# A change to a kernel

A Trainium2 kernel in Tile for eight cores. Each change is traced through the code before it is run; then its result is given, and at the end why.

## The inputs

From the reference program:

~~~python
kernel_name = 'mk_sandwich_d1_jaxref_r4_185ccd'
_drawn_inputs = setup_float32
def setup_float32(seed: int=0):
    np.random.seed(seed)
    _w = jnp.asarray
    def _L0_attn_setup():
        import jax, jax.numpy as jnp
        import numpy as np
        EMBED = 1024
        HEADS = 16
        HEAD_DIM = EMBED // HEADS
        ROT = 64
        B, S = (1, 512)
        MASK_VAL = -1000000000.0
        def _rotate_every_two(x):
            r = jnp.stack((x[..., 1::2], x[..., ::2]), axis=-1)
            return r.reshape(x.shape)
        def _fixed_pos_embedding(seq_len, rot_dim):
            inv_freq = 1.0 / 10000.0 ** (jnp.arange(0, rot_dim, 2, dtype=jnp.float32) / rot_dim)
            t = jnp.arange(seq_len, dtype=jnp.float32)
            sinusoid = jnp.einsum('i,j->ij', t, inv_freq)
            return (jnp.sin(sinusoid), jnp.cos(sinusoid))
        def _apply_rotary(x, sin, cos):
            sin = jnp.repeat(sin[None, :, None, :], 2, axis=3)
            cos = jnp.repeat(cos[None, :, None, :], 2, axis=3)
            return x * cos + _rotate_every_two(x) * sin
        key = jax.random.key(0)
        ks = jax.random.split(key, 5)
        sc = 0.02
        return {'hidden_states': jax.random.normal(ks[0], (B, S, EMBED), jnp.float32), 'Wq': jax.random.normal(ks[1], (EMBED, EMBED), jnp.float32) * sc, 'Wk': jax.random.normal(ks[2], (EMBED, EMBED), jnp.float32) * sc, 'Wv': jax.random.normal(ks[3], (EMBED, EMBED), jnp.float32) * sc, 'Wo': jax.random.normal(ks[4], (EMBED, EMBED), jnp.float32) * sc}
    _L0_attn_in = _L0_attn_setup()
    def _L0_ffn_setup():
        import jax, jax.numpy as jnp
        import numpy as np
        ALPHA = 32
        R = 16
        SCALING = ALPHA / R
        key = jax.random.key(0)
        k1, k2, k3, k4 = jax.random.split(key, 4)
        B_, S, D = (4, 512, 1024)
        H, r, O = (8, R, 1024)
        x = jax.random.normal(k1, (B_, S, D), dtype=jnp.float32)
        A = jax.random.normal(k2, (H, r, D), dtype=jnp.float32) * 0.02
        Bm = jax.random.normal(k3, (H, O, r), dtype=jnp.float32) * 0.02
        Wr = jax.random.normal(k4, (H, D), dtype=jnp.float32) * 0.02
        br = jnp.zeros((H,), dtype=jnp.float32)
        return {'x': x, 'A': A, 'B': Bm, 'Wr': Wr, 'br': br}
    _L0_ffn_in = _L0_ffn_setup()
    _d = {'L0_attn_hidden_states': _L0_attn_in['hidden_states'], 'L0_attn_Wq': _L0_attn_in['Wq'], 'L0_attn_Wk': _L0_attn_in['Wk'], 'L0_attn_Wv': _L0_attn_in['Wv'], 'L0_attn_Wo': _L0_attn_in['Wo'], 'L0_ffn_A': _L0_ffn_in['A'], 'L0_ffn_B': _L0_ffn_in['B'], 'L0_ffn_Wr': _L0_ffn_in['Wr'], 'L0_ffn_br': _L0_ffn_in['br']}
    _x0 = _d['L0_attn_hidden_states']
    _d['L0_attn_hidden_states'] = jax.random.normal(jax.random.fold_in(jax.random.key(0), 1), (4, 512, 1024), dtype=_x0.dtype)
    del _x0
    return _d
def setup_float32(seed=0):
    import zlib
    import numpy as np
    out = dict(_drawn_inputs(seed))
    spreads = {'L0_ffn_br': (0.0, 0.1)}
    factors = {}
    for name, (base, spread) in spreads.items():
        noise = np.random.default_rng([zlib.crc32(name.encode()), seed]).standard_normal(out[name].shape)
        drawn = base * np.exp(spread * noise) if base else spread * noise
        out[name] = jnp.asarray(drawn.astype(out[name].dtype))
    for name, factor in factors.items():
        out[name] = (out[name] * factor).astype(out[name].dtype)
    return out
def setup_inputs():
    return {k: jnp.asarray(v).astype(jnp.bfloat16) for k, v in setup_float32(0).items()}
~~~

## The kernel

This version passes the check below.

~~~python
import numpy as np
import ml_dtypes
from concourse import bass, mybir
from concourse.libnrt import (
    PhysicalAddress,
    get_dma_mask_from_physical,
    logical_to_physical_core_id,
)
ACT = mybir.ActivationFunctionType
OP = mybir.AluOpType
AX = mybir.AxisListType
ET = mybir.EngineType
BF = mybir.dt.bfloat16
F32 = mybir.dt.float32
EPS = 1e-5
NEG = -1.0e30
def input_shard_spec():
    return {
        "L0_attn_hidden_states": (("core_a", "core_b"), None, None),
        "L0_attn_Wq": (None, "hbm"),
        "L0_attn_Wk": (None, "hbm"),
        "L0_attn_Wv": (None, "hbm"),
    }
def _rope_table():
    inv = (1.0 / 10000.0 ** (np.arange(0, 64, 2, dtype=np.float32) / 64)).astype(np.float32)
    ang = np.arange(512, dtype=np.float32)[:, None] * inv[None, :]
    s, c = np.sin(ang), np.cos(ang)
    tab = np.zeros((128, 512), np.float32)
    for p in range(128):
        i = (p % 64) // 2
        tab[p] = (c[:, i] + s[:, i]) if p % 2 == 0 else (c[:, i] - s[:, i])
    return 0.25 * tab
def _consts():
    eye = np.eye(128, dtype=np.float32)
    basis = np.zeros((128, 128), np.float32)
    for i in range(0, 128, 2):
        basis[i, i] = basis[i, i + 1] = basis[i + 1, i] = 1.0
        basis[i + 1, i + 1] = -1.0
    r = np.arange(64)
    half = np.where(r[None, :] <= r[:, None], 0.0, NEG)
    lhs0, lhs1 = np.zeros((64, 128)), np.zeros((64, 128))
    lhs0[r, r] = 1.0
    lhs1[r[:63], 64 + r[:63]] = 1.0
    lhs1[63, 0:64] = 1.0
    rhs1 = half.copy()
    rhs1[63] = NEG
    low = np.tile(np.concatenate([lhs0, lhs1, half, rhs1], axis=1), (2, 1))
    return np.concatenate([eye, basis, low], axis=1).astype(ml_dtypes.bfloat16)
def _perm():
    eye = np.eye(128, dtype=np.float32)
    return np.concatenate([eye, np.roll(eye, 64, axis=1)], axis=0).astype(ml_dtypes.bfloat16)
def _pair():
    q = np.arange(128)
    return np.where(q[:, None] % 64 == q[None, :] % 64, 0.5, 0.0).astype(np.float32)
def _route(arm, rank):
    ph = logical_to_physical_core_id(arm.logical - arm.logical % 8 + rank, arm.node_id_4)
    return dict(
        pid=PhysicalAddress.from_phys(ph).pnc,
        routing_id=arm.pa.rid,
        dma_engine_mask=get_dma_mask_from_physical(arm.pa.phys, ph),
    )
def _engines(arm, src, dst):
    base = arm.logical - arm.logical % 8
    ps = logical_to_physical_core_id(base + src, arm.node_id_4)
    pd = logical_to_physical_core_id(base + dst, arm.node_id_4)
    return bin(get_dma_mask_from_physical(ps, pd)).count("1")
def kernel(tc, ins, outs):
    nc = tc.nc
    out = outs[0].ap().flatten_outer_dims()
    consts_d = nc.inline_tensor(_consts())
    rope_d = nc.inline_tensor(_rope_table())
    perm_d = nc.inline_tensor(_perm())
    pair_d = nc.inline_tensor(_pair())
    drams = dict(consts=consts_d, rope=rope_d, perm=perm_d, pair=pair_d)
    with (
        tc.sbuf_pool(name="w", bufs=1) as w,
        tc.sbuf_pool(name="wk", bufs=2) as wk,
        tc.sbuf_pool(name="sm", bufs=4) as sm,
        tc.psum_pool(name="ps", bufs=1) as ps,
    ):
        arecv = [w.tile([128, 4, 64], BF, name=f"arecv{t}") for t in range(4)]
        recv = [w.tile([128, 8, 512], BF, name=f"recv{t}") for t in range(4)]
        with tc.collective(
            replica_groups=[list(range(8))],
            shared_outs=[t[:] for t in arecv + recv],
            sems=8,
        ) as cc:
            _Kernel(tc, nc, ins, out, drams, w, wk, sm, ps, arecv, recv, cc).order()
class _Kernel:
    def __init__(self, tc, nc, ins, out, drams, w, wk, sm, ps, arecv, recv, cc):
        self.tc, self.nc, self.ins, self.out, self.d = tc, nc, ins, out, drams
        self.w, self.wk, self.sm, self.ps = w, wk, sm, ps
        self.arecv, self.recv, self.cc = arecv, recv, cc
    def load(self):
        nc, w, ins = self.nc, self.w, self.ins
        x = ins["L0_attn_hidden_states"]
        pid = nc.sync.partition_id()
        h = pid % 2
        self.xt = xt = w.tile([128, 4, 1024], BF, name="xt")
        self.cst = cst = w.tile([128, 5, 128], BF, name="cst")
        self.wv = w.tile([128, 8, 512], BF, name="wv")
        self.wkk = w.tile([128, 8, 512], BF, name="wkk")
        self.wq = w.tile([128, 8, 512], BF, name="wq")
        self.wo = w.tile([128, 8, 1024], BF, name="wo")
        self.rope = w.tile([128, 512], F32, name="rope")
        self.perm = w.tile([128, 128], BF, name="perm")
        self.pair = w.tile([128, 128], F32, name="pair")
        self.xo = w.tile([128, 4, 512], BF, name="xo")
        self.bn = w.tile([128, 8, 128], BF, name="bn")
        self.an = w.tile([128, 1024], BF, name="an")
        self.wrn = w.tile([8, 1024], BF, name="wrn")
        self.brb = w.tile([128, 8], BF, name="brb")
        nc.scalar.preload_act_table_set("natural_log_exp_and_others")
        for t in range(2):
            nc.sync.dma_start(out=xt[:, t, :], in_=x[0, t * 128:(t + 1) * 128, :])
        nc.scalar.dma_start(out=cst[:], in_=self.d["consts"][:, :].rearrange("p (a c) -> p a c", a=5))
        v = ins["L0_attn_Wv"][:, :].rearrange("(k p) c -> p k c", p=128)
        for g in range(2):
            nc.sync.dma_start(out=self.wv[:, g * 4:(g + 1) * 4, :], in_=v[:, g * 4:(g + 1) * 4, :])
        for g in range(2):
            for tile, name in ((self.wkk, "L0_attn_Wk"), (self.wq, "L0_attn_Wq")):
                v = ins[name][:, :].rearrange("(k p) c -> p k c", p=128)
                nc.sync.dma_start(out=tile[:, :, g * 256:(g + 1) * 256], in_=v[:, :, g * 256:(g + 1) * 256])
            if g == 0:
                nc.sync.dma_start(out=self.rope[:], in_=self.d["rope"][:, :])
                for t in range(2, 4):
                    nc.sync.dma_start(out=xt[:, t, :], in_=x[0, t * 128:(t + 1) * 128, :])
        nc.sync.dma_start(out=self.an[:], in_=ins["L0_ffn_A"][:, :, :].rearrange("h r d -> (h r) d"))
        nc.sync.dma_start(out=self.wrn[:], in_=ins["L0_ffn_Wr"][:, :])
        nc.sync.dma_start(out=self.bn[:], in_=ins["L0_ffn_B"][:, :, :].rearrange("h (p i) r -> p h (i r)", p=128))
        nc.sync.dma_start(out=self.brb[:], in_=ins["L0_ffn_br"][:].unsqueeze(0).to_broadcast([128, 8]))
        nc.sync.dma_start(out=self.perm[:], in_=self.d["perm"][bass.ds(h * 128, 128), :])
        wod = ins["L0_attn_Wo"]
        for g in range(2):
            row = h * 512 if g == 0 else 512 - h * 512
            nc.sync.dma_start(
                out=self.wo[:, g * 4:(g + 1) * 4, :],
                in_=wod[bass.ds(row, 512), :].rearrange("(k p) c -> p k c", p=128),
            )
        nc.sync.dma_start(out=self.pair[:], in_=self.d["pair"][:, :])
        for t in range(4):
            for g in range(2):
                nc.sync.dma_start(out=self.xo[g * 64:(g + 1) * 64, t, :],
                                  in_=x[0, bass.ds(h * 64 + t * 128, 64), g * 512:(g + 1) * 512])
        self.ident, self.basis = cst[:, 0, :], cst[:, 1, :]
        self.eps = w.tile([128, 1], F32, name="eps")
        nc.gpsimd.memset(self.eps[:], EPS)
        self.leps = w.tile([128, 1], F32, name="leps")
        nc.gpsimd.memset(self.leps[:], float(np.log(EPS / 256.0)))
        self.vt = w.tile([128, 4, 512], BF, name="vt")
        self.xnT = w.tile([128, 8, 512], BF, name="xnT")
        self.kqT = w.tile([128, 4, 2, 512], BF, name="kqT")
    def bank(self, tag, shape, dt=F32, bufs=1):
        return self.ps.tile(shape, dt, name=tag, bufs=bufs)
    def wide(self, shape):
        self.turn += 1
        return self.bank("kq" if self.turn > 8 else ("kq", "y", "pp")[self.turn % 3], shape)
    def tr(self, shape):
        return self.ps.tile(shape, BF, name="tr")
    def rsqrt(self, v, scale, bias):
        nc = self.nc
        lg = self.sm.tile([128, 1], F32, name="lg")
        nc.scalar.activation(lg[:], v, ACT.Ln, bias=bias, scale=scale)
        rs = self.sm.tile([128, 1], F32, name="rs")
        nc.scalar.activation(rs[:], lg[:], ACT.Exp, scale=-0.5)
        return rs[:], lg[:]
    def ln_stats(self, t):
        nc, sm, xt = self.nc, self.sm, self.xt
        st = sm.tile([128, 2, 6], F32, name="st")
        for g in range(2):
            nc.vector.bn_stats(st[:, g, :], xt[:, t, g * 512:(g + 1) * 512])
        mv = sm.tile([128, 2], F32, name="mv")
        nc.vector.bn_aggr(mv[:], st[:])
        r, _ = self.rsqrt(mv[:, 1:2], 1.0, self.eps[:])
        xn = self.xn[t] = self.wk.tile([128, 1024], BF, name="xn", bufs=4)
        nc.vector.tensor_scalar(xn[:], xt[:, t, :], mv[:, 0:1], r, op0=OP.subtract, op1=OP.mult)
    def ln_flip(self, t):
        nc, xn = self.nc, self.xn[t]
        tr = self.tr([128, 8, 128])
        for c in range(8):
            nc.tensor.transpose(tr[:, c, :], xn[:, c * 128:(c + 1) * 128], self.ident)
        nc.vector.tensor_copy(self.xnT[:, :, t * 128:(t + 1) * 128], tr[:])
    def vproj(self, t):
        nc = self.nc
        p = self.wide([128, 512])
        for c in range(8):
            nc.tensor.matmul(p[:], self.xnT[:, c, t * 128:(t + 1) * 128], self.wv[:, c, :], start=c == 0, stop=c == 7)
        nc.scalar.copy(self.vt[:, t, :], p[:])
    def kq_mm(self, j, u):
        nc = self.nc
        p = self.wide([128, 2, 256])
        for i, wt in enumerate((self.wkk, self.wq)):
            for c in range(8):
                nc.tensor.matmul(p[:, i, :], wt[:, c, j * 128:(j + 1) * 128], self.xnT[:, c, u * 256:(u + 1) * 256],
                                 start=c == 0, stop=c == 7)
        raw = self.wk.tile([128, 2, 256], BF, name="kqraw")
        nc.scalar.copy(raw[:], p[:])
        self.kqp[j, u] = p, raw
    def kq_rot(self, j, u):
        nc = self.nc
        p, raw = self.kqp.pop((j, u))
        nc.tensor.matmul(p[:].rearrange("p a b -> p (a b)"), self.basis, raw[:].rearrange("p a b -> p (a b)"),
                         start=True, stop=True)
        nc.vector.tensor_tensor(self.kqT[:, j, :, u * 256:(u + 1) * 256], p[:],
                                self.rope[:, u * 256:(u + 1) * 256].unsqueeze(1).to_broadcast([128, 2, 256]),
                                op=OP.mult)
    def scores(self, t, j):
        nc, kqT = self.nc, self.kqT
        if j == 0:
            self.ssum[t] = self.w.tile([128, 8], F32, name=f"ssum{t}")
        nk = 128 * (t + 1)
        s = [self.bank("s", [128, 512], bufs=3) for _ in range(2)]
        for e in range(2):
            r = slice(64 * e, 64 * e + 64)
            nc.tensor.matmul(s[e][:, 0:nk], kqT[r, j, 1, t * 128:(t + 1) * 128], kqT[r, j, 0, 0:nk],
                             start=True, stop=False, skip_group_check=True)
        for half in range(2):
            for e in range(2):
                r = slice(64 * e, 64 * e + 64)
                c0 = nk - 128 + 64 * half
                nc.tensor.matmul(s[e][:, c0:c0 + 64], self.cst[r, 2 + half, :],
                                 self.cst[r, 4, half * 64:(half + 1) * 64], start=False, stop=True,
                                 skip_group_check=True)
        p = self.wk.tile([128, 2, 512], BF, name="p", bufs=3)
        for e in range(2):
            nm = self.sm.tile([128, 1], F32, name="nm")
            nc.vector.tensor_reduce(nm[:], s[e][:, 0:nk], axis=AX.X, op=OP.max, negate=True)
            nc.scalar.activation(p[:, e, 0:nk], s[e][:, 0:nk], ACT.Exp, bias=nm[:],
                                 accum_out=self.ssum[t][:, 2 * j + e:2 * j + e + 1])
        self.probs[t, j] = p
    def flip(self, t, j):
        nc = self.nc
        p = self.probs.pop((t, j))
        tr = self.tr([128, 2, 4, 128])
        for e in range(2):
            for k in range(t + 1):
                nc.tensor.transpose(tr[:, e, k, :], p[:, e, k * 128:(k + 1) * 128], self.ident)
        pT = self.wk.tile([128, 2, 4, 128], BF, name="pT", bufs=3)
        if t > 1 and j % 2:
            nc.scalar.copy(pT[:, :, 0:t + 1, :], tr[:, :, 0:t + 1, :])
        else:
            nc.vector.tensor_copy(pT[:, :, 0:t + 1, :], tr[:, :, 0:t + 1, :])
        self.flips[t, j] = pT
    def values(self, t, j):
        nc = self.nc
        if j == 0:
            self.otok[t] = self.w.tile([128, 8, 64], BF, name=f"otok{t}")
        av = self.bank("av", [128, 2, 64])
        pT = self.flips.pop((t, j))
        for e in range(2):
            hd = 2 * j + e
            for k in range(t + 1):
                nc.tensor.matmul(av[:, e, :], pT[:, e, k, :], self.vt[:, k, hd * 64:(hd + 1) * 64],
                                 start=k == 0, stop=k == t, skip_group_check=True)
        rec = self.sm.tile([128, 2, 1], F32, name="rec")
        nc.vector.reciprocal(rec[:, :, 0], self.ssum[t][:, 2 * j:2 * j + 2])
        nc.vector.tensor_tensor(self.otok[t][:, 2 * j:2 * j + 2, :], av[:], rec[:].to_broadcast([128, 2, 64]),
                                op=OP.mult)
    def attn_close(self, t):
        nc, w = self.nc, self.w
        otok = self.otok[t]
        ot = otok[:].rearrange("p h d -> p (h d)")
        p = self.ps.tile([128, 4, 128], F32, name="tr")
        for c in range(4):
            nc.tensor.matmul(p[:, c, :], ot[:, c * 128:(c + 1) * 128], self.perm[:], start=True, stop=True,
                             skip_group_check=True)
        asend = w.tile([128, 4, 64], BF, name=f"asend{t}")
        aown = w.tile([128, 4, 64], BF, name=f"aown{t}")
        nc.vector.tensor_copy(asend[:], p[:, :, 64:128])
        nc.scalar.copy(aown[:], p[:, :, 0:64])
        return asend, aown
    def wo_center(self):
        nc, w = self.nc, self.w
        sums = w.tile([128, 8], F32, name="wosum")
        nm = w.tile([128, 8], F32, name="womean")
        for c in range(8):
            junk = self.wk.tile([128, 1024], BF, name="junk")
            nc.scalar.activation(junk[:], self.wo[:, c, :], ACT.Copy, accum_out=sums[:, c:c + 1])
            nc.vector.tensor_scalar(nm[:, c:c + 1], sums[:, c:c + 1], 1.0 / 1024.0, None, op0=OP.mult)
            nc.vector.tensor_scalar(self.wo[:, c, :], self.wo[:, c, :], nm[:, c:c + 1], None, op0=OP.subtract)
            yield
    def prepare(self):
        nc, w = self.nc, self.w
        self.aw = aw = w.tile([128, 8, 136], BF, name="aw")
        self.bm = bm = w.tile([128, 1024], BF, name="bm")
        mus = []
        for n, src in ((128, self.an), (8, self.wrn)):
            sm_ = w.tile([n, 1], F32, name=f"asum{n}")
            junk = self.wk.tile([128, 1024], BF, name="junk")
            nc.scalar.activation(junk[0:n, :], src[:], ACT.Copy, accum_out=sm_[:])
            mu = w.tile([n, 1], F32, name=f"amu{n}")
            nc.vector.tensor_scalar(mu[:], sm_[:], 1.0 / 1024.0, None, op0=OP.mult)
            nc.vector.tensor_scalar(src[:], src[:], mu[:], None, op0=OP.subtract)
        bp = w.tile([128, 8, 8, 16], BF, name="bp")
        nc.gpsimd.tensor_copy(bp[:], self.bn[:].rearrange("p h (i r) -> p i h r", i=8))
        yield
        for n, src, col in ((128, self.an, 0), (8, self.wrn, 128)):
            tr = self.tr([128, 8, n])
            for c in range(8):
                nc.tensor.transpose(tr[:, c, :], src[:, c * 128:(c + 1) * 128], self.ident[0:n, 0:n])
            nc.vector.tensor_copy(aw[:, :, col:col + n], tr[:])
            yield
        mv = w.tile([128, 4, 2], F32, name="xomv")
        for t in range(4):
            st = self.sm.tile([128, 1, 6], F32, name="sto")
            nc.vector.bn_stats(st[:, 0, :], self.xo[:, t, :])
            nc.vector.bn_aggr(mv[:, t, :], st[:])
        yield
        p = self.bank("pp", [128, 8])
        nc.tensor.matmul(p[:], self.pair[:], mv[:].rearrange("p a b -> p (a b)"), start=True, stop=True)
        self.nmx = w.tile([128, 8], F32, name="nmx")
        nc.vector.tensor_scalar(self.nmx[:], p[:], -1.0, None, op0=OP.mult)
        tr = self.tr([128, 8, 128])
        for i in range(8):
            nc.tensor.transpose(tr[:, i, :], bp[:, i, :, :].rearrange("p h r -> p (h r)"), self.ident)
        bsum = w.tile([128, 1], F32, name="bsum")
        braw = w.tile([128, 8, 128], BF, name="braw")
        nc.scalar.activation(braw[:], tr[:], ACT.Copy, accum_out=bsum[:])
        bmu = w.tile([128, 1], F32, name="bmu")
        nc.vector.tensor_scalar(bmu[:], bsum[:], 1.0 / 1024.0, None, op0=OP.mult)
        nc.vector.tensor_scalar(bm[:].rearrange("q (p i) -> q i p", i=8), braw[:], bmu[:], None, op0=OP.subtract)
        yield
        yield
        tr = self.tr([128, 8, 128])
        for c in range(8):
            nc.tensor.transpose(tr[:, c, :], bm[:, c * 128:(c + 1) * 128], self.ident)
        bT = w.tile([128, 8, 128], BF, name="bT")
        nc.vector.tensor_copy(bT[:], tr[:])
        yield
        g = self.bank("pp", [128, 128])
        for c in range(8):
            nc.tensor.matmul(g[:], bT[:, c, :], bT[:, c, :], start=c == 0, stop=c == 7)
        self.gram = w.tile([128, 2, 128], BF, name="gram")
        nc.vector.tensor_copy(self.gram[:, 0, :], g[:])
        nc.vector.tensor_tensor(self.gram[:, 1, :], g[:], self.gram[:, 0, :], op=OP.subtract)
    def sumsq(self, src, bias, p):
        nc = self.nc
        sq = self.sm.tile([128, 1], F32, name="sq")
        junk = self.wk.tile([128, 512], BF, name="junk2")
        nc.scalar.activation(junk[:], src, ACT.Square, bias=bias, accum_out=sq[:])
        nc.tensor.matmul(p, self.pair[:], sq[:], start=True, stop=True, skip_group_check=True)
        return p
    def post(self, t, aown):
        nc, sm, wk = self.nc, self.sm, self.wk
        yt, pt = (("y", "pp"), ("y", "pp"), ("kq", "s"), ("s", "s"))[t]
        nb = 3 if yt == "s" else 1
        y = self.bank(yt, [128, 512], bufs=nb)[:]
        pp = self.bank(pt, [128, 512], bufs=3 if pt == "s" else 1)[:]
        for c in range(8):
            src = aown if c < 4 else self.arecv[t]
            for g in range(2):
                nc.tensor.matmul(y[g * 64:(g + 1) * 64, :], src[:, c % 4, :], self.wo[:, c, g * 512:(g + 1) * 512],
                                 start=c == 0, stop=c == 7, skip_group_check=True)
        yield
        v1 = self.sumsq(y, 0.0, pp[:, 0:1])
        r1, _ = self.rsqrt(v1, 1.0 / 512.0, self.eps[:])
        yield
        x1 = wk.tile([128, 512], BF, name="x1")
        nc.vector.scalar_tensor_tensor(x1[:], y, r1, self.xo[:, t, :], op0=OP.mult, op1=OP.add)
        tr = self.bank(yt, [128, 4, 128], BF, nb)
        for c in range(4):
            nc.tensor.transpose(tr[:, c, :], x1[:, c * 128:(c + 1) * 128], self.ident)
        x1T = wk.tile([128, 4, 128], BF, name="x1T")
        nc.vector.tensor_copy(x1T[:], tr[:])
        yield
        r2, l2 = self.rsqrt(self.sumsq(x1[:], self.nmx[:, 2 * t:2 * t + 1], pp[:, 1:2]), 1.0 / 512.0, self.eps[:])
        w2 = sm.tile([128, 1], F32, name="w2")
        nc.scalar.activation(w2[:], l2, ACT.Exp, bias=self.leps[:])
        lw = pp[:, 8:144]
        for c in range(8):
            for dup in range(2):
                nc.tensor.matmul(lw[dup * 64:(dup + 1) * 64, :], x1T[:, c % 4, (c // 4) * 64:(c // 4 + 1) * 64],
                                 self.aw[:, c, :], start=c == 0, stop=c == 7, skip_group_check=True)
        z = sm.tile([128, 8], F32, name="z")
        nc.vector.scalar_tensor_tensor(z[:], lw[:, 128:136], r2, self.brb[:], op0=OP.mult, op1=OP.add)
        nz = sm.tile([128, 1], F32, name="nz")
        nc.vector.tensor_reduce(nz[:], z[:], axis=AX.X, op=OP.max, negate=True)
        ez = sm.tile([128, 8, 1], F32, name="ez")
        sz = sm.tile([128, 1], F32, name="sz")
        nc.scalar.activation(ez[:, :, 0], z[:], ACT.Exp, bias=nz[:], accum_out=sz[:])
        lo = wk.tile([128, 8, 16], BF, name="lo")
        nc.vector.tensor_tensor(lo[:], lw[:, 0:128].rearrange("p (h r) -> p h r", h=8),
                                ez[:].to_broadcast([128, 8, 16]), op=OP.mult)
        lof = lo[:].rearrange("p h r -> p (h r)")
        e3 = sm.tile([128, 1], F32, name="e3")
        nc.gpsimd.tensor_scalar(e3[:], sz[:], sz[:], w2[:], op0=OP.mult, op1=OP.mult)
        yield
        trl = self.bank(yt, [128, 128], BF, nb)
        nc.tensor.transpose(trl[:], lof, self.ident)
        loT = wk.tile([128, 128], BF, name="loT")
        nc.vector.tensor_copy(loT[:], trl[:])
        yield
        u = pp[:, 144:272]
        for i in range(2):
            nc.tensor.matmul(u, loT[:], self.gram[:, i, :], start=i == 0, stop=i == 1, skip_group_check=True)
        f = self.bank(yt, [128, 512], bufs=nb)[:]
        for g in range(2):
            nc.tensor.matmul(f[g * 64:(g + 1) * 64, :], loT[:, g * 64:(g + 1) * 64], self.bm[:, g * 512:(g + 1) * 512],
                             start=True, stop=True, skip_group_check=True)
        junk = wk.tile([128, 128], F32, name="junk3")
        q = sm.tile([128, 1], F32, name="q")
        nc.vector.tensor_tensor_reduce(junk[:], u, lof, 1.0, 0.0, OP.mult, OP.add, q[:])
        r3, _ = self.rsqrt(q[:], 1.0 / 1024.0, e3[:])
        nc.vector.scalar_tensor_tensor(self.recv[t][:, 0, :], f, r3, x1[:], op0=OP.mult, op1=OP.add)
    def exchange(self, xt=None, asend=None, gts=()):
        nc, cc = self.nc, self.cc
        outv = self.out.rearrange("(b t h k) c -> t k b h c", b=4, t=4, h=2)
        for arm in self.tc.SwitchCoreId([ET.Pool, ET.SP, ET.Activation] if gts else [ET.Pool]):
            r = arm.logical % 8
            if asend is not None:
                cc.remote_dma(self.arecv[xt][:], asend[:], remote_sem=cc.sems[xt], **_route(arm, r ^ 1))
                cc.wait_inc(cc.sems[xt], _engines(arm, r ^ 1, r), acquire=[self.arecv[xt][:]])
            for gt in gts:
                rv = self.recv[gt]
                if r:
                    cc.remote_dma(rv[:, r, :], rv[:, 0, :], remote_sem=cc.sems[4 + gt], **_route(arm, 0))
                    continue
                cc.wait_inc(cc.sems[4 + gt], sum(_engines(arm, q, 0) for q in range(1, 8)), acquire=[rv[:, 1:8, :]])
                for n in range(4):
                    g, hh = n // 2, n % 2
                    eng = nc.scalar if g and gt == 3 else nc.sync
                    eng.dma_start(out=outv[gt, :, :, hh, g * 512:(g + 1) * 512],
                                  in_=rv[g * 64:(g + 1) * 64, hh::2, :])
    def warm(self, n):
        if not n:
            return
        d = self.bank("tr", [128, 512])
        for _ in range(n):
            self.nc.tensor.matmul(d[:], self.dummy[:, 0:128], self.dummy[:], start=True, stop=True,
                                  skip_group_check=True)
    def order(self):
        self.kqp, self.probs, self.flips, self.ssum, self.otok, self.alive, self.posts = {}, {}, {}, {}, {}, [], []
        self.turn, self.xn = 0, {}
        self.dummy = self.w.tile([128, 512], BF, name="dummy")
        self.nc.vector.memset(self.dummy[:], 0.0)
        self.load()
        with self.tc.manual_schedule(engines={ET.PE, ET.Activation}):
            self.first()
        self.rest()
    def first(self):
        self.warm(11)
        for t in range(2):
            self.ln_stats(t)
        for t in range(2):
            self.ln_flip(t)
        for t in range(2):
            self.vproj(t)
        self.kq_mm(0, 0)
        for t in range(2, 4):
            self.ln_stats(t)
        self.kq_mm(1, 0)
        self.kq_rot(0, 0)
        self.kq_mm(2, 0)
        self.kq_rot(1, 0)
        for n in range(7):
            self.step(n)
    def advance(self):
        for g in list(self.posts):
            if next(g, self) is self:
                self.posts.remove(g)
    def rest(self):
        for n in range(7, 19):
            self.step(n)
        with self.tc.manual_schedule(engines={ET.PE}):
            while len(self.posts) > 1:
                self.advance()
                self.warm(1)
            self.exchange(gts=[2])
            while self.posts:
                self.advance()
                self.warm(2)
        self.exchange(gts=[3])
    def fill(self, n):
        if n in (1, 2):
            self.ln_flip(n + 1)
            if n == 1:
                self.kq_rot(3, 0)
            self.vproj(n + 1)
        kq = {0: (3, 0), 4: (0, 1), 6: (1, 1), 8: (2, 1), 10: (3, 1)}.get(n)
        if kq:
            self.kq_mm(*kq)
        rot = {0: (2, 0), 5: (0, 1), 7: (1, 1), 9: (2, 1), 11: (3, 1)}.get(n)
        if rot:
            self.kq_rot(*rot)
        if n == 1:
            self.centering = self.wo_center()
            self.posts.append(self.prepare())
        if n >= 1:
            next(self.centering, None)
        for _ in range(1 if n < 8 or n > 14 else 2):
            self.advance()
    def step(self, n):
        its = [(0, 0), (0, 1), (0, 2), (0, 3), (1, 0), (1, 1), (1, 2), (1, 3), (2, 0), (2, 1), (3, 0), (2, 2), (2, 3),
               (3, 1), (3, 2), (3, 3)]
        if n < 16:
            self.scores(*its[n])
        if 2 <= n < 18:
            self.flip(*its[n - 2])
        self.fill(n)
        if n >= 3:
            t, j = its[n - 3]
            self.values(t, j)
            if j == 3:
                asend, aown = self.attn_close(t)
                self.exchange(t, asend, [t - 2] if t >= 2 else [])
                self.alive.append((t, aown))
        if self.alive and (not self.posts or self.alive[0][0] >= 2):
            self.posts.append(self.post(*self.alive.pop(0)))
~~~

## The check

Each version is built for the chip and then run in the instruction-level simulator with its race detector on. The run must end, and the outputs must be finite and agree with the reference within bounds. A version can fail by a data race, a semaphore race, a deadlock, NaN or inf, wrong values, a read of memory that it has not written, or a refusal by the build. The simulator fills memory that was never written with NaN and refuses most reads of bytes that still belong to an earlier tile. Tile gives a tile its slot at its first write; tiles of one tag take their slots in the order in which the code first writes them, while other ready work may be reordered; a deadlock over slots is found when the kernel is built. The race detector takes semaphore waits and drains, with what follows from them, as order. Queue order serves between TensorE's matmuls and transposes, except in the row-tile case below; on another engine it does not order a compute instruction's write after an earlier compute instruction's read, whatever the distance. It also counts as data races, when nothing orders them, two engines on one PSUM bank and 32-partition quadrant, reads included; two matmuls from different row tiles of one tiling mode into one bank and quadrant; and two Pool instructions in which different Q7 cores both read or both write the same 16 partitions, the cores being counted from each operand's start partition. A wait on an engine's compute instruction covers its earlier compute instructions. Most reads of SBUF or PSUM bytes last written under another tensor's name are refused, padding included.

## Change 1, to the kernel above

~~~diff
--- before.py
+++ after.py
@@ -154,7 +154,7 @@
         return self.ps.tile(shape, dt, name=tag, bufs=bufs)
     def wide(self, shape):
         self.turn += 1
-        return self.bank("kq" if self.turn > 8 else ("kq", "y", "pp")[self.turn % 3], shape)
+        return self.bank("kq" if self.turn > 10 else ("kq", "y", "pp")[self.turn % 3], shape)
     def tr(self, shape):
         return self.ps.tile(shape, BF, name="tr")
     def rsqrt(self, v, scale, bias):
@@ -176,7 +176,7 @@
         nc.vector.tensor_scalar(xn[:], xt[:, t, :], mv[:, 0:1], r, op0=OP.subtract, op1=OP.mult)
     def ln_flip(self, t):
         nc, xn = self.nc, self.xn[t]
-        tr = self.tr([128, 8, 128])
+        tr = self.bank("av" if t % 2 else "tr", [128, 8, 128], BF)
         for c in range(8):
             nc.tensor.transpose(tr[:, c, :], xn[:, c * 128:(c + 1) * 128], self.ident)
         nc.vector.tensor_copy(self.xnT[:, :, t * 128:(t + 1) * 128], tr[:])
@@ -271,14 +271,18 @@
         return asend, aown
     def wo_center(self):
         nc, w = self.nc, self.w
-        sums = w.tile([128, 8], F32, name="wosum")
         nm = w.tile([128, 8], F32, name="womean")
-        for c in range(8):
-            junk = self.wk.tile([128, 1024], BF, name="junk")
-            nc.scalar.activation(junk[:], self.wo[:, c, :], ACT.Copy, accum_out=sums[:, c:c + 1])
-            nc.vector.tensor_scalar(nm[:, c:c + 1], sums[:, c:c + 1], 1.0 / 1024.0, None, op0=OP.mult)
-            nc.vector.tensor_scalar(self.wo[:, c, :], self.wo[:, c, :], nm[:, c:c + 1], None, op0=OP.subtract)
+        for g in range(2):
+            c4 = slice(4 * g, 4 * g + 4)
+            part = w.tile([128, 4, 512], F32, name="wopart")
+            nc.gpsimd.tensor_tensor(part[:], self.wo[:, c4, 0:512], self.wo[:, c4, 512:1024], op=OP.add)
+            for n in (256, 128, 64):
+                nc.gpsimd.tensor_tensor(part[:, :, 0:n], part[:, :, 0:n], part[:, :, n:2 * n], op=OP.add)
             yield
+            nc.vector.tensor_reduce(nm[:, c4], part[:, :, 0:64], axis=AX.X, op=OP.add)
+            nc.vector.tensor_scalar(nm[:, c4], nm[:, c4], 1.0 / 1024.0, None, op0=OP.mult)
+            for c in range(4 * g, 4 * g + 4):
+                nc.vector.tensor_scalar(self.wo[:, c, :], self.wo[:, c, :], nm[:, c:c + 1], None, op0=OP.subtract)
     def prepare(self):
         nc, w = self.nc, self.w
         self.aw = aw = w.tile([128, 8, 136], BF, name="aw")
@@ -342,11 +346,13 @@
         return p
     def post(self, t, aown):
         nc, sm, wk = self.nc, self.sm, self.wk
-        yt, pt = (("y", "pp"), ("y", "pp"), ("kq", "s"), ("s", "s"))[t]
+        yt, pt = (("s", "s"), ("y", "pp"), ("y", "pp"), ("kq", "s"))[t]
         nb = 3 if yt == "s" else 1
         y = self.bank(yt, [128, 512], bufs=nb)[:]
         pp = self.bank(pt, [128, 512], bufs=3 if pt == "s" else 1)[:]
         for c in range(8):
+            if c == 4:
+                yield
             src = aown if c < 4 else self.arecv[t]
             for g in range(2):
                 nc.tensor.matmul(y[g * 64:(g + 1) * 64, :], src[:, c % 4, :], self.wo[:, c, g * 512:(g + 1) * 512],
@@ -421,10 +427,10 @@
                     eng = nc.scalar if g and gt == 3 else nc.sync
                     eng.dma_start(out=outv[gt, :, :, hh, g * 512:(g + 1) * 512],
                                   in_=rv[g * 64:(g + 1) * 64, hh::2, :])
-    def warm(self, n):
+    def warm(self, n, tag="tr"):
         if not n:
             return
-        d = self.bank("tr", [128, 512])
+        d = self.bank(tag, [128, 512], bufs=3 if tag == "s" else 1)
         for _ in range(n):
             self.nc.tensor.matmul(d[:], self.dummy[:, 0:128], self.dummy[:], start=True, stop=True,
                                   skip_group_check=True)
@@ -438,11 +444,12 @@
             self.first()
         self.rest()
     def first(self):
-        self.warm(11)
+        self.warm(11, "s")
         for t in range(2):
             self.ln_stats(t)
-        for t in range(2):
-            self.ln_flip(t)
+        self.ln_flip(0)
+        self.warm(3, "s")
+        self.ln_flip(1)
         for t in range(2):
             self.vproj(t)
         self.kq_mm(0, 0)
@@ -465,33 +472,38 @@
             while len(self.posts) > 1:
                 self.advance()
                 self.warm(1)
-            self.exchange(gts=[2])
+            self.exchange(gts=[3])
             while self.posts:
                 self.advance()
                 self.warm(2)
-        self.exchange(gts=[3])
+        self.exchange(gts=[0])
     def fill(self, n):
-        if n in (1, 2):
-            self.ln_flip(n + 1)
-            if n == 1:
-                self.kq_rot(3, 0)
-            self.vproj(n + 1)
-        kq = {0: (3, 0), 4: (0, 1), 6: (1, 1), 8: (2, 1), 10: (3, 1)}.get(n)
-        if kq:
-            self.kq_mm(*kq)
-        rot = {0: (2, 0), 5: (0, 1), 7: (1, 1), 9: (2, 1), 11: (3, 1)}.get(n)
-        if rot:
-            self.kq_rot(*rot)
+        if n == 0:
+            self.kq_mm(3, 0)
+            self.kq_rot(2, 0)
+            self.ln_flip(2)
         if n == 1:
+            self.ln_flip(3)
+            self.kq_rot(3, 0)
+            self.kq_mm(0, 1)
             self.centering = self.wo_center()
+        if n == 2:
+            self.vproj(2)
+            self.kq_rot(0, 1)
+        if n == 4:
+            self.vproj(3)
             self.posts.append(self.prepare())
-        if n >= 1:
+        if n in (3, 5, 7):
+            self.kq_mm((n - 1) // 2, 1)
+        if n in (4, 6, 8):
+            self.kq_rot((n - 2) // 2, 1)
+        if n in (1, 4, 7):
             next(self.centering, None)
-        for _ in range(1 if n < 8 or n > 14 else 2):
+        for _ in range(1 if n < 4 or n > 14 else 2):
             self.advance()
     def step(self, n):
-        its = [(0, 0), (0, 1), (0, 2), (0, 3), (1, 0), (1, 1), (1, 2), (1, 3), (2, 0), (2, 1), (3, 0), (2, 2), (2, 3),
-               (3, 1), (3, 2), (3, 3)]
+        its = [(1, 0), (1, 1), (1, 2), (1, 3), (2, 0), (2, 1), (3, 0), (2, 2), (3, 1), (2, 3), (3, 2), (0, 0), (3, 3),
+               (0, 1), (0, 2), (0, 3)]
         if n < 16:
             self.scores(*its[n])
         if 2 <= n < 18:
@@ -502,7 +514,7 @@
             self.values(t, j)
             if j == 3:
                 asend, aown = self.attn_close(t)
-                self.exchange(t, asend, [t - 2] if t >= 2 else [])
+                self.exchange(t, asend, {3: [1], 0: [2]}.get(t, []))
                 self.alive.append((t, aown))
-        if self.alive and (not self.posts or self.alive[0][0] >= 2):
+        if self.alive and (not self.posts or self.alive[0][0] in (0, 3)):
             self.posts.append(self.post(*self.alive.pop(0)))
~~~

### Trace

1. Hunks in order.
 - `wide` switches to "kq" only after turn 10.
 - `ln_flip` puts odd t in bank "av".
 - `wo_center` sums on Pool through a new tile `wopart`, [128,4,512] F32, in two yields.
 - `post` gets new tags per t and a `yield` at c == 4.
 - `warm` takes a tag, and `first` uses "s" and adds `warm(3, "s")`.
 - `rest`, `fill` and `step` reorder t as 1, 2, 3, 0. The exchanges become t=3 with [1], t=0 with [2], then [3], then [0].

2. Do the wide turns deadlock on a slot? By hand:
 - vproj0 y(1), vproj1 pp(2), kq_mm(0,0) kq(3), (1,0) y(4), (2,0) pp(5).
 - At n=0, (3,0) takes kq(6), after `kq_rot(0, 0)` in `first` freed it.
 - n=1: rot(3,0), then (0,1) on y(7), freed by rot(1,0).
 - n=2: vproj(2) pp(8), freed by rot(2,0) in fill(0).
 - n=3: (1,1) kq(9). n=4: vproj(3) y(10), freed by rot(0,1) at n=2.
 - n=5: (2,1) kq(11), after rot(1,1) at n=4. n=7: (3,1) kq(12), after rot(2,1) at n=6. rot(3,1) comes at n=8.
 Each earlier holder is drained before the next request. `kqraw` with two buffers never has three live.

3. Is any score issued before its keys? (1,0) at n=0 uses rot(0,0); (1,1) uses rot(1,0), from `first`; (1,2) at n=2 uses rot(2,0), fill 0; (1,3) at n=3 uses rot(3,0), fill 1. (2,0) at n=4 needs u=1 of j=0, rotated at fill 2. (2,1) at n=5 has fill 4; (2,2) at n=7 has fill 6; (2,3) at n=9 has fill 8. (3,0) at n=6, (3,1) at 8, (3,2) at 10 and (3,3) at 12 follow those same rotations. `kq_mm(0, 1)` at n=1 reads xnT columns 256:512, written by ln_flip(2) in fill 0 and ln_flip(3) just before. For values, (2,0) at n=7 has vt 2 from n=2 and (3,0) at n=9 has vt 3 from n=4. For each t, j rises 0 to 3, so `ssum[t]` and `otok[t]` exist in time.

4. Does the transpose in "av" fit? [128,8,128] BF is 2048 bytes, one bank. ln_flip(1) and ln_flip(3) are copied out by `tensor_copy` before `values` first takes "av" at n=3. `values` writes both [64] halves before its read. PSUM still has kq, y, pp, av, tr and three s: eight banks.

5. The "s" warm tiles are never read, and scores later write those slots from 64-row tiles. Could this be an unordered row-tile pair? The warm matmuls use all 128 rows, a different tiling mode. Moreover the first score reads `kqT` written by the VectorE multiply of `kq_rot(0, 0)`, which waited on a PE matmul issued after both warm calls; that wait covers the earlier PE instructions. Score matmuls for e=0 and e=1 go to separate tiles, and a slot's next use follows its readers.

6. `wo_center` by hand.
 - First next, n=1: part = wo[:, 0:4, 0:512] + wo[:, 0:4, 512:1024], then folds 256, 128, 64. Each fold's second source range and its target are disjoint, leaving 64 partial sums.
 - Second next, n=4: `tensor_reduce` gives [128,4] in `nm[:, c4]`, scaled by 1/1024, and chunks 0..3 are centred. The second `wopart` then waits for the first one's reduce, already issued in code before it.
 - Third next, n=7: chunks 4..7 are centred and the generator ends.
 All operands are SBUF, legal for GpSimd, and sums are fp32. Every operand starts at partition 0, so each Q7 core touches its own 16 partitions.
 Removing `wosum` leaves no reader of it.

7. Space: wopart adds 8192 bytes. The large w tiles sum to about 147000 bytes with it and wk to about 35000, roughly 182000 plus small tiles, against about 208 KiB usable per the Trainium skill's SBUF page. It is not near the limit.

8. Is `prepare` done before the first post? It is appended in fill 4 and needs eight nexts: fills 4, 5, 6, 7 give two each, and it is removed in fill 7. Its "pp" uses at nexts 5 and 8 follow vproj(2). At the end of step 6 t=1 becomes alive but posts is nonempty; post(1) is appended at the end of step 7, after centering finished.

9. Post now needs seven nexts. Is every recv written before its exchange is traced?
 - post(1): fills 8 (1,2), 9 (3,4), 10 (5,6), 11 (7). The exchange with [1] is at n=15.
 - post(2): appended at n=12; fill 13 (1,2), 14 (3,4), 15 (5), 16 (6), 17 (7). The exchange with [2] is at n=18, one step later.
 - post(3): appended at n=15; fills 16, 17, 18 give three. post(0) is appended at n=18. The loop runs four trips: post(3) reaches 7 and is removed, post(0) reaches 4. Then `exchange(gts=[3])`.
 - post(0): nexts 5, 6, 7, then `exchange(gts=[0])`.
 All four recv tiles are written in time, and each of 1, 2, 3, 0 is sent once.

10. Slots of the late posts. post(3) takes kq (last wide holder gone at n=8) and one s; scores end at n=15 and its first s write is later. post(0) takes y and pp in s, so with post(3)'s pp three are live. Its x1 transpose needs a fourth, but y's last reader, the `x1` instruction, precedes it, so y's slot is free; the same holds for trl and f. post(1) and post(2) use y and pp in turn: 11 ends before 13 begins. `x1`, `x1T`, `lo` and `loT` have two buffers and never more than two holders: post(3) has its final read of x1 traced before post(0) writes its own.

11. The new yield leaves y's accumulation open. Does another start clear its bits? y is alone in its bank; g=0 and g=1 lie in different quadrants, each with start only at c == 0. The intervening PE work writes other tiles' banks. The second half reads `arecv[t]`, acquired by an exchange traced in `attn_close`'s step, before the post exists.

12. Can the exchanges lock? sems[xt] and sems[4+gt] are each waited once. Each arm sends asend before its `wait_inc`, and a core's recv send waits only for its pair. Core 0's wait for recv[2] follows its own send of asend for t=0, so no peer depends on it any further. With [3], `nc.scalar` DMAs now sit before post(0)'s tail on ScalarE, delaying it on core 0; the peers send recv[3] without waiting on that tail. Activation is among the switched engines whenever gts is nonempty. post(0)'s `e3` on Pool is only delayed.

13. Weighing: no stale read, slot cycle or unordered access was found. The riskiest new access is the exchange of recv[2] at n=18, closed by post(2)'s seventh next in fill 17; the warm tile in "s" is closed by the kq_rot wait chain. The forecast is a pass, with residual risk in how manual order and blocked Pool or ScalarE queues combine.

Verdict before the run: it passes the check (chance of passing: 83 in 100).

### Result

The version passed the check.

## Why change 1 passed

A near version deadlocked:

~~~text
concourse.bass_interp.DeadlockException: Deadlock detected!
Tile kq_544 (needed by I-545, InstMatmult from kernel.py::187) is waiting for a slot of tag 'kq' (without tag= or offset=, a tile's tag is its name) of pool 'ps' (bufs=1); all of that tag's slots are held by kq_493.
If the tiles on a line above must be live at the same time, raise bufs= for their tag or give some of them another tag.
Core 0, ins I-546, InstMatmult from kernel.py::187 deadlocked waiting for instruction I-545, InstMatmult from kernel.py::187 to start in instruction I-546
[cut]
~~~

From that version to this one:

~~~diff
--- before.py
+++ after.py
@@ -155,5 +155,5 @@
     def wide(self, shape):
         self.turn += 1
-        return self.bank("kq" if self.turn > 8 else ("kq", "y", "pp")[self.turn % 3], shape)
+        return self.bank("kq" if self.turn > 10 else ("kq", "y", "pp")[self.turn % 3], shape)
     def tr(self, shape):
         return self.ps.tile(shape, BF, name="tr")
@@ -503,5 +503,5 @@
             self.advance()
     def step(self, n):
-        its = [(1, 0), (1, 1), (1, 2), (1, 3), (2, 0), (2, 1), (2, 2), (3, 0), (2, 3), (3, 1), (3, 2), (0, 0), (3, 3),
+        its = [(1, 0), (1, 1), (1, 2), (1, 3), (2, 0), (2, 1), (3, 0), (2, 2), (3, 1), (2, 3), (3, 2), (0, 0), (3, 3),
                (0, 1), (0, 2), (0, 3)]
         if n < 16:
~~~

The riskiest place is `vproj(3)` in `fill(4)`. It is `wide` turn 10 and stands before `kq_rot(1, 1)` in the same `fill`.

The rule comes from the code and the message: with one slot per tag, a tile's first write waits until the holder's last use. `first()` runs steps 0 to 6 under `manual_schedule` for PE, so PE follows code order.

In the near version, `self.turn > 8` gave turn 10 "kq". Turn 9, `kq_mm(1, 1)` at n=3, still held it until its rotation, behind `vproj(3)` on PE. The message fits: kq_544 waits on kq_493, and the named line, counted from the diff's line numbers, is the matmul of `vproj`. The holder kq_493 is turn 9: tiles of one tag are first written in code order, and turn 9 is the last "kq" tile written before turn 10.

With `self.turn > 10`, turn 10 takes "y". Its holder, turn 7, was rotated by `kq_rot(0, 1)` at n=2. Turns 11 and 12 on "kq" each follow the previous rotation. Before change 1, both late `vproj` calls were turns 7 and 8, so `> 8` was safe.

The `its` line prevents another fault, not run: the near order scored (2, 2) at n=6 and (2, 3) at n=8. Those scores precede `fill` in the step whose `kq_rot` writes their keys.

On a chip. No chip run of this version is shown, and a pass in the simulator leaves that open.

The trace in hindsight. Step 2 decided it: it numbers all twelve `wide` turns and puts `vproj(3)` on y, "freed by rot(0,1) at n=2". Step 3 does the same for the keys of (2, 2) and (2, 3), at n=7 and n=9.

The slot counts of step 2, the byte sums of step 7, and the eight and seven nexts of steps 8 and 9 all recount.

Step 13's doubt about manual order and blocked queues was left as a guess; the pass settles it for the simulator. Here `cc.wait_inc` itself only declares a count and holds no engine; the reads of the acquired buffers wait.

To carry over. When calls that share single-slot PSUM tags through a turn counter are moved under a manual PE order, number every turn again and check that each slot's last use comes earlier in code than the next first write. Check as well that each reordered score follows the step that writes its keys.
